# A change to a kernel

A Trainium2 kernel in raw Bass. Each change is traced through the code before it is run; then its result is given, and at the end why.

## The inputs

The reference program's inputs, by name, type and shape:

~~~text
x: float32 [16, 512, 128]
adj: float32 [512, 512]
L0_gnn_alpha_train: float32 [512]
L0_gnn_w: float32 [128, 128]
L0_gnn_d: float32 [128]
L0_gnn_fc_in_w: float32 [128, 128]
L0_gnn_fc_in_b: float32 [128]
L1_gnn_Wg0: float32 [128, 128]
L1_gnn_bg0: float32 [128]
L1_gnn_Wg1: float32 [128, 128]
L1_gnn_bg1: float32 [128]
L1_gnn_Wih: float32 [4, 512, 128]
L1_gnn_Whh: float32 [4, 512, 128]
L1_gnn_bih: float32 [4, 512]
L1_gnn_bhh: float32 [4, 512]
L2_gnn_W1: float32 [256, 128]
L2_gnn_b1: float32 [256]
L2_gnn_g1: float32 [256]
L2_gnn_be1: float32 [256]
L2_gnn_W2: float32 [128, 256]
L2_gnn_b2: float32 [128]
L2_gnn_g2: float32 [128]
L2_gnn_be2: float32 [128]
L3_gnn_W_lin: float32 [128, 128]
L3_gnn_W_val: float32 [128, 128]
L3_gnn_a: float32 [4, 32]
L3_gnn_W_out: float32 [128, 128]
L3_gnn_src: int32 [256]
L3_gnn_dst: int32 [256]
~~~

## The kernel

This version passes the check below. Parts that the changes do not touch are left out, as marked.

~~~python
import math
from contextlib import ExitStack
import concourse.bass as bass
from concourse import mybir
ALU = mybir.AluOpType
ACT = mybir.ActivationFunctionType
AX = mybir.AxisListType
F32 = mybir.dt.float32
F32R = mybir.dt.float32r
I32 = mybir.dt.int32
P = 128
EPS = 1e-5
# ... lines 13 to 17 left out
QB = 4
# ... lines 19 to 51 left out
def phase_operators(nc, sh, d):
    C, D, N = sh.C, sh.D, sh.N
    with ExitStack() as ctx:
# ... lines 55 to 79 left out
        NE = sh.NE
        K = NE // P
        R = sh.R
# ... lines 83 to 98 left out
        weightb = sb("weightb", [P, K, R])
        weights = sb("weights", [R, NE])
# ... lines 101 to 106 left out
        S = {n: sem(n) for n in names}
        a_in = [sem(f"a_in_{c}") for c in range(C)]
        order = ["wT", *(f"LT{j}" for j in range(C)), "R", "L2T0", "R2", "L2T1", "UA", "R34", "L2T2", "R58", "L2T3",
                 "PERM", "SMALL", "TA", "FR03", "FR47", "FR8", "UB", "L3T0", "TB", "V", "UC", "L3T1", "TC", "LG", "UD",
                 "L3T2", "L3T3", "BIAS"]
        at = {n: i for i, n in enumerate(order)}
        his = [n for n in order if n[:2] in ("LT", "L2", "L3") and n != "LG"]
# ... lines 114 to 127 left out
        def _(sp):
# ... lines 129 to 131 left out
            for k, name in enumerate(("src", "dst")):
# ... lines 133 to 135 left out
            for q in range(sh.NB // QB):
# ... lines 137 to 139 left out
                if q == 0:
                    for k, name in enumerate(("src", "dst")):
# ... lines 142 to 148 left out
        def _(pool):
# ... lines 150 to 162 left out
            for k, value in enumerate(sh.const_values):
# ... lines 164 to 171 left out
        def _(act):
# ... lines 173 to 192 left out
            act.activation(sh.lg[:, :], weights[:, :], ACT.Ln, bias=tiny[0:R, 0:1])
        @block.vector
        def _(dve):
# ... lines 196 to 202 left out
            def split(name):
# ... lines 204 to 248 left out
            for j in range(C):
                split(f"LT{j}")
            copy("R", RP[:, 1, :], bank("R")[:, 0:D])
# ... lines 252 to 256 left out
            split("L2T0")
# ... lines 258 to 269 left out
            split("L2T1")
# ... lines 271 to 278 left out
            split("L2T2")
# ... lines 280 to 290 left out
            split("L2T3")
            copy("PERM", ss[:, :, :], bank("PERM").rearrange("p (j e) -> p j e", j=2))
            copy("SMALL", sh.sc[:, :], bank("SMALL")[:, 0:K])
# ... lines 294 to 310 left out
            split("L3T0")
# ... lines 312 to 314 left out
            for k in range(K):
                ins = dve.tensor_scalar(weightb[:, k, :], ones[:, 0:R], weight[:, k:k + 1], None, ALU.mult)
# ... lines 317 to 320 left out
            split("L3T1")
            vectors_turned(2)
            copy("LG", weights[:, :], bank("LG")[0:R, 0:NE])
# ... lines 324 to 329 left out
            split("L3T2")
# ... lines 331 to 333 left out
            split("L3T3")
            copy("BIAS", sh.bias0[:, :, :], bank("BIAS").rearrange("p (c d) -> p c d", d=D))
        @block.tensor
        def _(pe):
            def begin(name, needs=()):
                upto = max([at[name] - 7] + [at[n] + 1 for n in needs])
                if upto > 0:
                    pe.wait_ge(S["dve_tile"], upto)
# ... lines 342 to 387 left out
            begin("R", ["wT"])
            done(pe.matmul(bank("R")[:, 0:D], wTd[:, :], wT[:, :], start=True, stop=True))
            l_power(2, 0)
            r_power("R2", 1, 1, "R")
# ... lines 392 to 421 left out
            for j in range(NCO):
                sizes.setdefault(rows_of(j)[0], []).append(j)
# ... lines 424 to 433 left out
            for k in range(K):
                ins = pe.matmul(bank("LG")[0:R, 0:NE], weightb[:, k, :], perm[:, k, :], start=(k == 0),
# ... lines 436 to 447 left out
class NormBuffers:
# ... lines 449 to 460 left out
    def apply_on_dve(self, dve, n, b, chunks=None, other=None):
        scale, shift = other or (self.scale, self.shift)
        C = self.sh.C
        for c in range(C) if chunks is None else chunks:
# ... lines 465 to 468 left out
def take_over(nc, sh, later):
    C, D, N, NB, J, NE = sh.C, sh.D, sh.N, sh.NB, sh.J, sh.NE
    bn = {}
    at = [-(-sh.region // 32) * 32]
    def room(name, shape, dt=F32, offset=None):
        t = nc.alloc_sbuf_tensor_at("z_" + name, shape, dt, offset=at[0] if offset is None else offset)
        if offset is None:
# ... lines 476 to 478 left out
    first = later - (NB - QB) * row
# ... lines 480 to 501 left out
    assert at[0] <= first
    sh.free_to = first
    sh.consts_at = first - 5120
    sh.hidden = room("hidden", [P, NB, J, N], offset=first)
# ... lines 506 to 511 left out
def phase_main(nc, sh, d):
    C, D, N, NB = sh.C, sh.D, sh.N, sh.NB
    NQ = NB // QB
    I, F, G, O = range(4)
    with ExitStack() as ctx:
# ... lines 517 to 551 left out
        J, K = sh.J, sh.NE // P
# ... lines 553 to 580 left out
        S = {n: sem("m_" + n) for n in names}
# ... lines 582 to 588 left out
        NS = len(steps)
        NF = sum(t > 0 for _, t, _ in steps)
        HS = sum(t < p_ - 1 for p_, t, _ in steps)
        def first_step(p_):
            return next(k for k in range(NS) if steps[k][0] == p_)
        def end_step(p_):
            return max(k for k in range(NS) if steps[k][0] == p_) + 1
# ... lines 596 to 606 left out
        HF = NS - HS
        def hf_before(k):
            return sum(t == p_ - 1 for p_, t, _ in steps[:k])
        def hs_before(k):
            return sum(t < p_ - 1 for p_, t, _ in steps[:k])
        set_tiles = [("A", j) for j in range(C)] + [("rs", 0), ("WI", 2), ("WI", 3), ("WH", 1), ("WH", 2), ("deg", 0), ("WI", 0),
                                                    ("WI", 1), ("WH", 0)]
        NSET = len(set_tiles)
        DEG = set_tiles.index(("deg", 0))
        FIRST_SUMS = set_tiles.index(("rs", 0))
        def turned_before(n):
            return sum(kind in ("A", "WI", "WH") for kind, _ in set_tiles[:n])
        def taps(q, b):
            return [("xt", q, b)] + [("y", q, b, r, c) for r in (1, 2) for c in range(C)]
        def back(q, b):
            return [("b", q, b, c) for c in range(C)] + [("xb", q, b)]
        def giant(kind, q, a):
            return [(kind, q, a, j) for j in (0, 1)] + ([("th", q, a)] if kind == "t" else [])
        def mix(q, b, layer):
            return [("c", q, b, layer, c) for c in range(C)]
        def weigh(q, b, layer):
            return [("v", q, b, layer)] + ([("relu", q, b)] if layer == 0 else [])
        def first_norm(q, a):
            return [("st1", q, a, 0), ("st1", q, a, 1), ("ln1", q, a)]
        def applied(q, b):
            return [("sh1", q, b // 2)] * (b % 2 == 0) + [("ap1", q, b)]
        def split(q, j):
            return [("xs", q, j)]
        def stages(q):
            return [taps(q, 0), split(q, 2), back(q, 0), taps(q, 1), split(q, 3), back(q, 1), giant("t", q, 0),
                    taps(q, 2), giant("s", q, 0), first_norm(q, 0), back(q, 2), applied(q, 0), taps(q, 3),
                    applied(q, 1), split(q, 4), back(q, 3), split(q, 5), giant("t", q, 1), mix(q, 0, 0), mix(q, 1, 0),
                    giant("s", q, 1), weigh(q, 0, 0), first_norm(q, 1), weigh(q, 1, 0), mix(q, 0, 1), applied(q, 2),
                    applied(q, 3), split(q, 6), mix(q, 1, 1), split(q, 7), weigh(q, 0, 1), weigh(q, 1, 1), mix(q, 2, 0),
                    split(q + 1, 0) if q < NQ - 1 else [], mix(q, 3, 0), split(q + 1, 1) if q < NQ - 1 else [],
                    weigh(q, 2, 0), weigh(q, 3, 0), mix(q, 2, 1), mix(q, 3, 1), weigh(q, 2, 1), weigh(q, 3, 1)]
        def norm2(q, b0, b1):
            return [("st2", q, b) for b in range(b0, b1)] + [("ln2", q, b0, b1)]
        def applied2(q, b0, b1):
            return [("sh2", q, b0, b1)] + [("ap2", q, b) for b in range(b0, b1)]
        def aggregated(n):
            return [("a", n, c) for c in range(C)]
        def widened(n):
            return [("w", n, j) for j in range(J)]
        def adjacency():
            return [[("xz", 0), ("dia",), ("at", 0)], [("at", 1), ("ah", 0)], [("ah", 1), ("al", 0), ("at", 2)],
                    [("al", 1), ("at", 3), ("ah", 2)], [("ah", 3), ("wt", 0), ("al", 2)], [("al", 3), ("wt", 1)],
                    [("xz", 1)]]
        def with_adjacency(parts):
            setup, merged = iter(adjacency()), []
            begin_ = parts.index(mix(NQ - 1, 2, 0))
            for n, part in enumerate(parts):
                merged.append(part)
                if n >= begin_ and part:
                    merged.append(next(setup, []))
            return merged + list(setup)
        HELD = 3
        def batch_norm():
            parts = [[("io",)]]
            for n in range(NB - QB - HELD):
                parts += [aggregated(n)] + [[("xz", n + 2)]] + ([widened(n - 1)] if n else [])
                parts += [[("gz", n)]] if n < C else [[("gs", n - C)]] if n < C + K else []
            return parts
        def flat(parts):
            return [item for part in parts for item in part]
        def prologue():
            sets = [("set", n) for n in range(NSET)]
            late = iter(sets[C + 1:])
            parts = [split(0, 0), split(0, 1), taps(0, 0)[:1], sets[0:C], taps(0, 0)[1:], split(0, 2), taps(0, 1),
                     split(0, 3), back(0, 0), [("own", 0)], taps(0, 2), [("own", 1)], back(0, 1), sets[C:C + 1],
                     [next(late)], [("own", 2)], giant("t", 0, 0), taps(0, 3), [("own", 3)],
                     giant("s", 0, 0), first_norm(0, 0), back(0, 2), applied(0, 0), [next(late)]]
            parts += [split(0, 4), applied(0, 1), split(0, 5), back(0, 3), [next(late)], giant("t", 0, 1)]
            rest = stages(0)
            rest = rest[rest.index(giant("t", 0, 1)) + 1:]
            for part in rest:
                parts.append(part)
                if part and part[0][0] in ("v", "s"):
                    parts.append([next(late, None)])
            parts.append(list(late))
            return [item for item in flat(parts) if item is not None] + [("H", 0, 0)]
        WORK = {"xt": 43, "y": 68, "b": 156, "t": 272, "s": 272, "c": 68, "r": 43, "at": 43, "wt": 43, "a": 68, "w": 68}
        def work_of(item):
# ... lines 690 to 695 stand in the diff
        order = prologue()
        for q_ in range(NQ):
# ... lines 698 to 717 stand in the diff
                first_, second_ = halves
                cut_ = next((i + 1 for i, item in enumerate(first_) if item[0] in EVACUATED or item[-1] == C - 1), 0)
                extra = {1: [("r", q_ - 1, 0)], 2: [("r", q_ - 1, 1)], 3: [("r", q_ - 1, 2), ("st2", q_ - 1, 0)],
                         4: [("r", q_ - 1, 3), ("st2", q_ - 1, 1)], 5: [("st2", q_ - 1, 2), ("st2", q_ - 1, 3)],
                         6: [("ln2", q_ - 1, 0, QB)], 7: [("sh2", q_ - 1, 0, QB), ("ap2", q_ - 1, 0)],
                         8: [("ap2", q_ - 1, 1)], 9: [("ap2", q_ - 1, 2)],
                         10: [("ap2", q_ - 1, 3)]}.get(k_, []) if q_ else []
                order += first_[:cut_] + before + first_[cut_:] + [("X", q_, k_)] + second_ + extra + [("L", q_, k_)]
        z_, q_ = NB - QB, NQ - 1
        order += [("r", q_, 0), ("r", q_, 1), ("C", q_, NS - 1)] + aggregated(z_ - 3) + [("xz", z_ - 1)]
        order += norm2(q_, 0, 2) + widened(z_ - 4) + aggregated(z_ - 2) + [("r", q_, 2), ("r", q_, 3)]
        order += applied2(q_, 0, 2) + [("xz", z_)] + widened(z_ - 3) + norm2(q_, 2, 4) + aggregated(z_ - 1)
        order += [("xz", z_ + 1)] + widened(z_ - 2) + widened(z_ - 1) + applied2(q_, 2, 4) + aggregated(z_)
        order += [("xz", z_ + 2)] + aggregated(z_ + 1) + [("xz", z_ + 3)] + widened(z_) + aggregated(z_ + 2)
        order += widened(z_ + 1) + aggregated(z_ + 3) + widened(z_ + 2) + widened(z_ + 3)
        ring, high = {}, {}
        for item_ in order:
            kind_ = item_[0]
            if kind_ in EVACUATED:
                name_ = item_
            elif kind_ == "a" and item_[2] == C - 1:
                name_ = item_[:2]
            elif kind_ in ("y", "c") and item_[4] == C - 1:
                name_ = item_[:4]
            else:
                continue
            ring[name_] = len(ring)
            if kind_ in ("xt", "y", "b", "a", "w") or name_ == ("wt", 0) or kind_ == "c" and item_[3] == 1:
                high[name_] = len(high)
        norms = [item_[1:] for item_ in order if item_[0] == "ln2"]
        mixes = [name for name in ring if name[0] == "c"]
        def mixed(q, b, layer):
            return mixes.index(("c", q, b, layer)) % BABY
        def bank(n):
            return sh.psum[:, 4 + n % 4, :]
        def y_of(q, b):
            return ypair[b % 2 if q == 0 else 0]
        def xs_reader(q, j):
            if j < 2:
                return ring["c", q - 1, QB - 2 + j, 0] if q else None
            return ring["y", q, j - 2, 2] if j < QB + 2 else ring["c", q, j - QB - 2, 0]
        def powers_used(eng):
            eng.wait_ge(S["ring_free"], ring["s", NQ - 1, QB // 2 - 1, 1] + 1)
        def set_target(kind, j, part):
            if kind == "A":
                return AT[part][:, j, :]
            return WI[:, j % 2, part, :, :] if kind == "WI" else WH[:, part, :, :]
        def bank_like(n, kind):
            o = sh.psum[:, n % 4, :]
            return o if kind == "A" else o.rearrange("p (g h) -> p g h", g=4)
        def by_pair(o):
            return o.rearrange("p (c b d) -> p c b d", c=2, b=2)
        def chunks(j):
            return slice(2 * j, 2 * j + 2)
        def pair_rows(q, a):
            n = QB * q + 2 * a
            return slice(n, n + 2)
        block = ctx.enter_context(nc.Block())
        @block.sync
        def _(sp):
            sp.dma_start(Wg0[:, :], d["L1_gnn_Wg0"]).then_inc(S["g_in"], 16)
            sp.dma_start(Wg1, d["L1_gnn_Wg1"]).then_inc(S["g_in"], 16)
            sp.dma_start(bg0, d["L1_gnn_bg0"].rearrange("(o h) -> o h", o=1).broadcast_to([P, D]))\
                .then_inc(S["g_in"], 16)
            sp.dma_start(bg1[:, :], d["L1_gnn_bg1"].rearrange("(h o) -> h o", o=1)).then_inc(S["g_in"], 16)
            sp.dma_start(wih[:, :, :].rearrange("p k (g h) -> p k g h", g=4),
                         d["L1_gnn_Wih"].rearrange("k (g p) h -> p k g h", p=P)).then_inc(S["w_in"], 16)
            sp.dma_start(whh[:, 0:MAX_SKIP - 1, :].rearrange("p k (g h) -> p k g h", g=4),
                         d["L1_gnn_Whh"][1:MAX_SKIP].rearrange("k (g p) h -> p k g h", p=P))\
                .then_inc(S["w_in"], 16)
            sp.dma_start(bi[:, :, :], d["L1_gnn_bih"].rearrange("k (g p) -> p k g", p=P)).then_inc(S["b_in"], 16)
            sp.dma_start(bh[:, :, :], d["L1_gnn_bhh"].rearrange("k (g p) -> p k g", p=P)).then_inc(S["b_in"], 16)
            def spilled(kind, j):
                return spill[j if kind == "WI" else MAX_SKIP + j]
            def slot(kind, j):
                if kind == "WI":
                    return WI[:, j % 2, :, :, :].rearrange("p a g h -> p (a g h)").bitcast(F32)
                return WH[:, :, :, :].rearrange("p a g h -> p (a g h)").bitcast(F32)
            for n, (kind, j) in enumerate(set_tiles):
                if kind == "deg":
# ... lines 798 to 809 left out
            def batch_norm_loads():
# ... lines 811 to 819 left out
                for k, name in enumerate(("W_lin", "W_val", "W_out")):
                    sp.dma_start(bn["aw"][:, k, :], d[f"L3_gnn_{name}"]).then_inc(S["aw_in"], 16)
                for k, name in enumerate(("b", "g", "be")):
# ... lines 823 to 828 left out
            for q in range(NQ):
                sp.wait_ge(gate_mm[O], NS * q + end_step(1))
                load("WI", 2)
                sp.wait_ge(gate_mm[O], NS * q + end_step(2))
                load("WI", 3)
                load("WH", 1)
                sp.wait_ge(gate_mm[O], NS * q + end_step(3))
# ... lines 836 to 840 left out
                if q < NQ - 1:
                    sp.wait_ge(gate_mm[O], NS * q + end_step(4))
# ... lines 843 to 845 left out
        def _(pe):
# ... lines 847 to 974 left out
            def from_input(q, k):
# ... lines 976 to 982 left out
                pe.wait_ge(S["xs_done"], NS * q + k + 1)
                for gate in gates_of(t):
                    per = NF if gate == F else NS
# ... lines 986 to 1001 left out
            for item in order:
# ... lines 1003 to 1032 left out
        def _(act):
# ... lines 1034 to 1043 left out
            def split_x(q, j):
                if xs_reader(q, j) is not None:
# ... lines 1046 to 1077 left out
            def split_h(q, k):
# ... lines 1079 to 1082 left out
                elif t == 0:
                    last = max(i for i in range(k) if steps[i][0] == p_ - 1
                               and (steps[i][2] == s if p_ > 2 else steps[i][2] // 2 == s))
                    act.wait_ge(S["h_done"], HF * q + hf_before(last) + 1)
                wait(act, gate_mm[O], NS * q + k - 1)
                act.activation(like(xh[:, s % 2, :], p_, n), hv, ACT.Copy).then_inc(S["x_hi"], 1)
            def lstm(q, k):
# ... lines 1090 to 1093 left out
                for gate in gates_of(t):
                    per = NF if gate == F else NS
# ... lines 1096 to 1099 left out
                    else:
                        wait(act, S["c_done"], NS * q + k)
# ... lines 1102 to 1104 left out
            def cell_tanh(q, k):
                p_, t, s = steps[k]
                n = view(p_, t, s, q)[1]
                act.wait_ge(S["c_done"], NS * q + k + 1)
# ... lines 1109 to 1139 left out
            for item in order:
# ... lines 1141 to 1178 left out
        def _(dve):
# ... lines 1180 to 1288 left out
            def apply_second(q, b):
                made = next(i for i, (q_, b0, b1) in enumerate(norms) if q_ == q and b0 <= b < b1)
# ... lines 1291 to 1336 left out
            def source_mask(k):
                if k == 0:
                    dve.wait_ge(S["iota_done"], 1)
                dve.tensor_scalar(sh.GsT[:, k, :], bn["iota"][:, :], sh.sc[:, k:k + 1], None, ALU.is_equal)
            def lstm(q, k):
# ... lines 1342 to 1344 left out
                def gate_is_there(gate):
                    per = NF if gate == F else NS
# ... lines 1347 to 1358 left out
            def hidden(q, k):
                p_, t, s = steps[k]
                hv, n = view(p_, t, s, q)
                dve.wait_ge(S["tanh_done"], NS * q + k + 1)
# ... lines 1363 to 1401 left out
            for item in order:
# ... lines 1403 to 1466 left out
        def _(pool):
# ... lines 1468 to 1500 left out
            def split_h(q, k):
                p_, t, s = steps[k]
                hv, n = view(p_, t, s, q)
                pool.wait_ge(S["x_hi"], NS * q + k + 1)
# ... lines 1505 to 1510 left out
            for item in order:
# ... lines 1512 to 1530 left out
def phase_batchnorm(nc, sh, d):
    C, D, N, NB = sh.C, sh.D, sh.N, sh.NB
    NP, NQ = NB // 2, NB // QB
    J = d["L2_gnn_W1"].shape[0] // P
    with ExitStack() as ctx:
# ... lines 1536 to 1541 left out
        R, NE, NH, DH = sh.R, sh.NE, *d["L3_gnn_a"].shape
        ss = sh.ss
        at = [sh.consts_at]
# ... lines 1545 to 1549 left out
        pf, pr = sh.pf, sh.pr = tuple(kept(name, [R, NE]) for name in ("pf", "pr"))
        same = sh.same = kept("same", [P, NE // P, NE])
        wide = sh.wide = kept("wide", [P, 2 * R - NH])
        bsc = sh.bsc = kept("bsc", [P, J + 1])
        bsh = sh.bsh = kept("bsh", [P, J + 1])
        ne = sb("ne", [R, NE])
# ... lines 1556 to 1560 left out
        S = {n: sem("b_" + n) for n in names}
# ... lines 1562 to 1567 left out
        def _(pe):
            def second(i, last):
# ... lines 1570 to 1579 left out
        def _(act):
            def second(i, last):
# ... lines 1582 to 1590 left out
        def _(dve):
# ... lines 1592 to 1606 left out
                    .then_inc(S["bn_done"], 1)
                dve.wait_ge(S["bn_done"], k + 1)
            def second_stats(n):
                dve.wait_ge(S["o_out"], n + 1)
                dve.bn_stats(st2[:, 0, bass.ds(n, 1), :], O2[:, bass.ds(n, 1), :]).then_inc(S["ost_done"], 1)
            def second(i, last):
                for b in range(QB):
                    n = QB * i + b
                    dve.wait_ge(S["o_mm"], n + 1)
                    dve.tensor_scalar(O2[:, bass.ds(n, 1), :], sh.psum[:, 4 + b, :], par2[:, 0, 0:1], None, ALU.add)\
                        .then_inc(S["o_out"], 1)
                    if not isinstance(i, int) or n >= 1:
                        second_stats(n - 1)
            def edge_constants():
                dve.wait_ge(S["wide0"], 1)
                dve.wait_ge(S["acol_in"], 16)
                for h in range(NH):
                    rows = slice(h * DH, (h + 1) * DH)
                    dve.tensor_copy(wide[rows, R - NH + h:R - NH + h + 1], acol[rows, 0:1])
                for k in range(NE // P):
                    dve.tensor_scalar(same[:, k, :], ss[:, 0, :], sh.sc[:, k:k + 1], None, ALU.is_equal)
                link(dve.tensor_tensor(ne[:, 1:NE], ss[0:R, 0, 1:NE], ss[0:R, 0, 0:NE - 1], ALU.not_equal))
                dve.tensor_scalar(pf[:, 1:NE], ne[:, 1:NE], LOWEST, None, ALU.mult)
                dve.tensor_scalar(pr[:, 0:NE - 1], ne[:, 1:NE], LOWEST, None, ALU.mult)
                dve.memset(pf[:, 0:1], LOWEST)
                dve.memset(pr[:, NE - 1:NE], LOWEST)
            batch_norm(list(range(J)), 0)
            edge_constants()
            peeled(dve, NQ, second)
            second_stats(NB - 1)
            dve.wait_ge(S["ost_done"], NB)
            batch_norm([J], 1)
        @block.gpsimd
        def _(pool):
            def batch_norm(cols, k):
                pool.wait_ge(S["bmv_done"], k + 1)
                n = cols.stop - cols.start
                pool.tensor_tensor(bsc[:, cols], bmv[:, cols, 1], sh.const[:, sh.EPS, 0:n], ALU.add).then_inc(S["bve"], 1)
                pool.wait_ge(S["bve"], k + 1)
                pool.tensor_tensor(bsc[:, cols], bsc[:, cols], sh.const[:, sh.ROOT, 0:n], ALU.pow).then_inc(S["brstd"], 1)
            pool.memset(wide[:, :], 0.0).then_inc(S["wide0"], 1)
            batch_norm(slice(0, J), 0)
            batch_norm(slice(J, J + 1), 1)
def phase_attention(nc, sh, d, out):
    C, D, N, NB = sh.C, sh.D, sh.N, sh.NB
    NE = sh.NE
    K = NE // P
    NH, DH = d["L3_gnn_a"].shape
    NQ = NB // QB
    R = sh.R
    AHEAD, BEHIND = 5, 9
    with ExitStack() as ctx:
        sb, sem = allocators(nc, ctx)
        GZ, GsT, WT, lg = sh.GZ, sh.GsT, sh.aWT, sh.lg
        pf, pr, same, wide = sh.pf, sh.pr, sh.same, sh.wide
        UV = sb("aUV", [P, NB, 2 * NE])
        V = UV[:, :, NE:2 * NE].rearrange("p n (k d) -> p n k d", k=K)
        XH = sb("aXH", [P, 2, N], F32R)
        XL = sb("aXL", [P, 2, N], F32R)
        assert nc.sbuf_base <= sh.consts_at
        sb("constants", [P, (sh.free_to - nc.sbuf_base) // 4])
        Z = sb("aZ", [P, QB, N])
        Y = sb("aY", [P, QB, N])
        lr = sb("lr", [P, QB, NE])
        sco = sb("sco", [R, NQ, NE])
        s1 = sb("s1", [R, NQ, NE])
        s2 = sb("s2", [R, NQ, NE])
        exT = sb("exT", [P, NQ, K * R])
        inverse = sb("inverse", [P, NQ, K * R])
        aT = sb("aT", [P, K, NB, NH])
        va = sb("va", [P, QB, K, D])
        vah = sb("vah", [P, QB, K, D], F32R)
        val = sb("val", [P, QB, K, D], F32R)
        norms = [(sb(f"n{k}work", [P, 3, NB * C]), sb(f"n{k}scale", [P, NB * C]), sb(f"n{k}shift", [P, NB * C]))
                 for k in (3, 4)]
        assert nc.sbuf_base <= sh.outputs_at
        O2, tmp = sh.outputs, sh.A
        norm = sh.norm
        names = ("z_done", "pe_dve", "dve_free", "pe_act", "act_free", "sc_mm", "own", "var3", "root3", "shift3",
                 "var4", "root4", "shift4", "x3_dve", "x3_act", "xh_done", "xl_done", "lr_done", "sc_done", "sd_done", "ex_done",
# ... lines 1687 to 1693 stand in the diff
                    ("sh3", 1), ("ap3", 1), ("xs", 1), ("p3", 2), ("T", 3), ("s3", 3)]
        def slot(k):
            t, m = k + AHEAD, k - BEHIND
            g, part = divmod(k - 6, QB)
            softmax = part if 0 <= g < NQ else None
            closing = False
            ready = [i for i, (b0, b1) in enumerate(GROUPS3) if b1 == t and k > 1] + [2] * (k == 0) + [3] * (k == 1)
            items = [("p3", i) for i in ready if i > 2]
            if 0 <= m + 1 < NB:
                items += [("vh", m + 1)]
            if k == 0:
                items += [("z", t)]
            if t + 1 < NB:
                items += [("z", t + 1)]
            if 0 <= k - 2 < NB:
                items += [("lr", k - 2)]
            if softmax == 0:
                items += [("sc", g), ("mx", g), ("df", g)]
            if 0 <= m - 2 < NB:
                items += [("R", m - 2)]
            if 0 <= m + 1 < NB:
                items += [("vl", m + 1)]
            if softmax == 0 and closing:
                items += [("ex", g)]
            if 0 <= m - 2 < NB:
                items += [("s4", m - 2)] + [("v4", i) for i, (b0, b1) in enumerate(GROUPS4) if b1 == m - 1]
            if k < NB:
                items += [("G", k)]
            if k == 0:
                items += [("T", t - 1)]
            if t < NB:
                items += [("T", t)]
            if 4 <= k + 2 < NB:
                items += [("xs", k + 2)]
            if softmax == 0 and not closing:
                items += [("ex", g)]
            if 0 <= k - 1 < NB:
                items += [("U", k - 1)]
            if softmax == 1 and not closing:
                items += [("at", g), ("ec", g)]
            items += [("sh3", i) for i in ready]
            items += [("ap3", n) for n in ((2,), (3, 4))[k] if n < NB] if k < 2 else [("ap3", k + 3)] * (k + 3 < NB)
            if k < 2:
                items += [("xs", k + 2)]
            if k == 0:
                items += [("s3", t - 1), ("v3", 3)]
            if t < NB:
                items += [("s3", t)] + [("v3", i) for i, (b0, b1) in enumerate(GROUPS3) if b1 == t + 1]
            if 0 <= m < NB:
                items += [("S", m)]
            if 0 <= k - 2 < NB:
                items += [("W", k - 2)]
            if softmax == 1 and not closing:
                items += [("dn", g)]
            if 0 <= m - 1 < NB:
                items += [("P", m - 1)]
            if softmax == 0 and closing:
                items += [("at", g), ("ec", g), ("dn", g)]
            if 0 <= m + 2 < NB:
                items += [("va", m + 2)]
            items += [("p4", i) for i, (b0, b1) in enumerate(GROUPS4) if b1 == m - 1]
            for i, (b0, b1) in enumerate(GROUPS4):
                if b1 == m - 2:
                    items += [("sh4", i)]
# ... lines 1758 to 1776 stand in the diff
                dve_ring[item_] = len(dve_ring)
            elif item_[0] in ("G", "U", "S"):
                act_ring[item_] = len(act_ring)
        DVE_BANKS, ACT_BANKS = (0, 1, 6), (2, 3, 4, 5)
        def dve_bank(item):
            return sh.psum[:, DVE_BANKS[dve_ring[item] % len(DVE_BANKS)], :]
        def act_bank(item):
            return sh.psum[:, ACT_BANKS[act_ring[item] % len(ACT_BANKS)], :]
        def xb(n):
            return sh.X[:, :, n, :]
        def by_chunk(ap):
            return ap.rearrange("p (c d) -> p c d", c=C)
        def group_of(groups, n):
            return next(g for g, (b0, b1) in enumerate(groups) if b0 <= n < b1)
        def weighted_low(eng, n):
            eng.wait_ge(S["va_hi"], n + 1)
            if n and low_on_dve(n) != low_on_dve(n - 1):
                eng.wait_ge(S["va_lo"], n)
            low_part(eng, val[:, n % QB, :, :], va[:, n % QB, :, :], vah[:, n % QB, :, :])\
                .then_inc(S["va_lo"], 1)
        block = ctx.enter_context(nc.Block())
        @block.sync
        def _(sp):
            ov = out.rearrange("b (c p) d -> p c b d", p=P)
            done = halved = 0
            for item in order:
                if item[0] == "ap4":
                    n = item[1]
                    done, halved = done + 1, halved + (len(chunks4(n)[0]) > 0)
                    if chunks4(n)[0]:
                        sp.wait_ge(S["x4_dve"], halved)
                    sp.wait_ge(S["x4_act"], done)
                    sp.dma_start(ov[:, :, n, :], sh.X[:, :, n, :]).then_inc(S["stored"], 16)
            sp.wait_ge(S["stored"], 16 * NB)
        @block.tensor
        def _(pe):
            def begin_dve(item):
                n = dve_ring[item]
                wait(pe, S["dve_free"], n - len(DVE_BANKS) + 1)
            def begin_act(item):
                n = act_ring[item]
                wait(pe, S["act_free"], n - len(ACT_BANKS) + 1)
            def turned(n):
                pe.wait_ge(S["z_done"], n + 1)
                begin_dve(("T", n))
                for c in range(C):
                    cols = slice(c * P, (c + 1) * P)
                    ins = pe.transpose(dve_bank(("T", n))[:, cols], tmp[:, n % QB, cols], sh.ident[:, :])
                ins.then_inc(S["pe_dve"], 1)
            def gather(n):
                pe.wait_ge(S["xl_done"], n + 1)
                begin_act(("G", n))
                for c in range(C):
                    cols = slice(c * D, (c + 1) * D)
                    for part in (XH, XL):
                        ins = pe.matmul(act_bank(("G", n)), part[:, n % 2, cols], GZ[:, c, :, :],
                                        start=(c == 0 and part is XH), stop=(c == C - 1 and part is XL))
                ins.then_inc(S["pe_act"], 1)
            def project_edges(n):
                pe.wait_ge(S["act_free"], act_ring["G", n] + 1)
                begin_act(("U", n))
                to = act_bank(("U", n))
                pe.matmul(to[:, 0:NE], WT[:, 0, :], Z[:, n % QB, 0:NE], start=True, stop=True)
                for k in range(K):
                    cols = slice(NE + k * P, NE + (k + 1) * P)
                    ins = pe.matmul(to[:, cols], Z[:, n % QB, cols], WT[:, 1, :], start=True, stop=True)
                ins.then_inc(S["pe_act"], 1)
            def scores(n):
                b = n % QB
                if b == 0:
                    wait(pe, S["sc_done"], n // QB)
                pe.wait_ge(S["lr_done"], n + 1)
                pe.matmul(sh.psum[0:R, 7, 0:NE], wide[:, R - NH - NH * b:2 * R - NH - NH * b], lr[:, b, :],
                          start=(b == 0), stop=(b == QB - 1)).then_inc(S["sc_mm"], 1)
            def attention_turned(g):
                to = dve_bank(("at", g))
                pe.wait_ge(S["ex_done"], g + 1)
                begin_dve(("at", g))
                for k in range(K):
                    ins = pe.transpose(to[:, k * R:(k + 1) * R], s2[:, g, k * P:(k + 1) * P], sh.ident[0:R, 0:R])
                ins.then_inc(S["pe_dve"], 1)
            def denominators(g):
                to = dve_bank(("dn", g))
                pe.wait_ge(S["dve_free"], dve_ring["at", g] + 1)
                begin_dve(("dn", g))
                for k in range(K):
                    for j in range(K):
                        ins = pe.matmul(to[:, k * R:(k + 1) * R], same[:, j, k * P:(k + 1) * P],
                                        exT[:, g, j * R:(j + 1) * R], start=(j == 0), stop=(j == K - 1))
                ins.then_inc(S["pe_dve"], 1)
            def scatter(n):
                pe.wait_ge(S["va_lo"], n + 1)
                begin_act(("S", n))
                for k in range(K):
                    for part in (vah, val):
                        ins = pe.matmul(act_bank(("S", n)), part[:, n % QB, k, :], GsT[:, k, :],
                                        start=(k == 0 and part is vah), stop=(k == K - 1 and part is val))
# ... lines 1874 to 1881 left out
            for kind, n in order:
# ... lines 1883 to 1892 left out
                elif kind == "dn":
# ... lines 1894 to 1899 left out
        def _(act):
# ... lines 1901 to 1916 left out
            def weighted_high(n):
# ... lines 1918 to 1920 left out
                act.activation(vah[:, n % QB, :, :], va[:, n % QB, :, :], ACT.Copy).then_inc(S["va_hi"], 1)
            def apply(n, k, chunks):
                act.wait_ge(S[f"shift{k}"], group_of((GROUPS3, GROUPS4)[k - 3], n) + 1)
# ... lines 1924 to 1928 left out
            for item in order:
# ... lines 1930 to 1940 left out
                elif kind == "ex":
                    exponentials(n)
                elif kind == "vh":
# ... lines 1944 to 1946 left out
                elif kind == "ap4":
                    apply(n, 4, chunks4(n)[1]).then_inc(S["x4_act"], 1)
        @block.vector
        def _(dve):
# ... lines 1951 to 1991 left out
            def exponentials_copied(g):
                dve.wait_ge(S["pe_dve"], dve_ring["at", g] + 1)
                dve.tensor_copy(exT[:, g, :], dve_bank(("at", g))[:, 0:K * R]).then_inc(S["dve_free"], 1)
            def attention(g):
                dve.wait_ge(S["pe_dve"], dve_ring["dn", g] + 1)
                link(dve.reciprocal(inverse[:, g, :], dve_bank(("dn", g))[:, 0:K * R]))
# ... lines 1998 to 2007 left out
            for item in order:
# ... lines 2009 to 2011 left out
                elif kind == "R":
# ... lines 2013 to 2026 left out
                elif kind == "sc":
                    dve.wait_ge(S["sc_mm"], QB * n + QB)
                    dve.tensor_tensor(sco[:, n, :], sh.psum[0:R, 7, 0:NE], lg[:, :], ALU.add).then_inc(S["sc_done"], 1)
                elif kind == "mx":
                    maximum(n)
                elif kind == "df":
                    dve.tensor_tensor(s1[:, n, :], sco[:, n, :], s2[:, n, :], ALU.subtract).then_inc(S["sd_done"], 1)
                elif kind == "ec":
                    exponentials_copied(n)
                elif kind == "dn":
                    attention(n)
                elif kind == "vl" and low_on_dve(n):
                    weighted_low(dve, n)
                elif kind == "s4":
                    ins = row_stats(("P", n))
                    if any(n + 1 == b1 for _, b1 in GROUPS4):
                        link(ins)
                elif kind == "v4":
                    variances(rows_of(GROUPS4, n), norms[1][0]).then_inc(S["var4"], 1)
                elif kind == "sh4":
                    shifts(4, n, rows_of(GROUPS4, n))
                elif kind == "ap4" and chunks4(n)[0]:
                    dve.wait_ge(S["shift4"], group_of(GROUPS4, n) + 1)
                    apply(n, 4, chunks4(n)[0]).then_inc(S["x4_dve"], 1)
        @block.gpsimd
        def _(pool):
# ... lines 2053 to 2058 left out
            def weighted(n):
                pool.wait_ge(S["dve_free"], dve_ring["dn", n // QB] + 1)
                if n >= QB:
                    pool.wait_ge(S["va_lo"], n - QB + 1)
                for k in range(K):
                    ins = pool.tensor_tensor(va[:, n % QB, k, :].rearrange("p (h e) -> p h e", h=NH),
# ... lines 2065 to 2067 left out
            for kind, n in order:
# ... lines 2069 to 2073 left out
                elif kind == "va":
                    weighted(n)
                elif kind == "vl" and not low_on_dve(n):
                    weighted_low(pool, n)
                elif kind == "p4":
                    roots(4, GROUPS4, n)
def diffusion_gnn_stack(nc, out, **d):
    sh = Shared()
    sh.NB, sh.N, sh.D = d["x"].shape
    sh.C = sh.N // P
    assert sh.D == P and sh.NB % QB == 0 and sh.N == 512
    with ExitStack() as ctx:
# ... lines 2086 to 2097 left out
        sh.R = QB * d["L3_gnn_a"].shape[0]
# ... lines 2099 to 2103 left out
        sh.sc = sb("sc", [P, sh.NE // P])
        sh.lg = sb("lg", [sh.R, sh.NE])
# ... lines 2106 to 2136 left out
~~~

## The check

Each version is built for the chip and then run in the instruction-level simulator with its race detector on. The run must end, and the outputs must be finite and agree with the reference within bounds. A version can fail by a data race, a semaphore race, a deadlock, NaN or inf, wrong values, a read of memory that it has not written, or a refusal by the build. The simulator fills memory that was never written with NaN and refuses most reads of bytes that still belong to an earlier tile.

## Change 1, to the kernel above

~~~diff
--- before.py
+++ after.py
@@ -690,6 +690,21 @@
             if item[0] == "v":
                 return 88 if item[3] == 0 else 68
             return WORK.get(item[0], 0)
+        def follows(a, b):
+            if a is None:
+                return False
+            pair_ = a[0], b[0]
+            return pair_ in (("y", "b"), ("b", "t"), ("t", "s"), ("c", "v")) or pair_ == ("v", "c") and b[3] == 1
+        def cuts(filling):
+            places, spent, last, after = [(0, 0, 0)], 0, None, 0
+            for n, item in enumerate(filling):
+                if work_of(item):
+                    if last:
+                        places.append((after, spent, 0 if follows(last, item) else NEAR))
+                    last, after = item, n + 1
+                    spent += work_of(item)
+            return places + [(len(filling), spent, 0)]
+        NEAR = 150
         FILL = {(1, True): 450, (2, True): 700, (2, False): 360, (3, True): 660, (3, False): 430, (4, True): 520,
                 (4, False): 350}
         EVACUATED = ("xt", "b", "t", "s", "v", "r", "at", "wt", "w")
@@ -698,20 +713,19 @@
             filling = flat(stages(q_ + 1)) if q_ < NQ - 1 else flat(batch_norm())
             if q_ == NQ - 2:
                 filling = flat(with_adjacency(stages(q_ + 1)))
-            at_, spent, goal = 0, 0, 0
+            places = cuts(filling)
+            at_, goal = 0, 0
             scale_ = sum(map(work_of, filling)) / sum(FILL[p_, t_ == 0] for p_, t_, _ in steps)
             for k_ in range(NS):
                 p_, t_, _ = steps[k_]
                 halves = []
                 for part_ in (0.5, 1.0) if t_ else (1.0, 1.0):
                     upto = goal + FILL[p_, t_ == 0] * scale_ * part_
-                    now = []
-                    while at_ < len(filling) and (spent + work_of(filling[at_]) / 2 <= upto or work_of(filling[at_]) == 0
-                                                  or k_ == NS - 1 and part_ == 1.0):
-                        spent += work_of(filling[at_])
-                        now.append(filling[at_])
-                        at_ += 1
-                    halves.append(now)
+                    to_ = min((place for place in places if place[0] >= at_), key=lambda place: abs(place[1] - upto) + place[2])[0]
+                    if k_ == NS - 1 and part_ == 1.0:
+                        to_ = len(filling)
+                    halves.append(filling[at_:to_])
+                    at_ = to_
                 goal += FILL[p_, t_ == 0] * scale_
                 before = [("C", q_, k_ - 1)] if k_ else [("C", q_ - 1, NS - 1)] if q_ else []
                 before += [("H", q_, k_ + 1)] if k_ < NS - 1 else [("H", q_ + 1, 0)] if q_ < NQ - 1 else []
@@ -1687,7 +1701,7 @@
                  "soft", "va_done", "va_hi", "va_lo", "x4_dve", "x4_act", "stored")
         S = {n: sem("a_" + n) for n in names}
         GROUPS3 = [(0, 1), (1, 2), (2, 3)] + [(b, min(b + 2, NB)) for b in range(3, NB, 2)]
-        GROUPS4 = [(0, 4), (4, 8), (8, 12), (12, 14), (14, 15), (15, 16)]
+        GROUPS4 = [(0, 4), (4, 7), (7, 9), (9, 11), (11, 13), (13, 15), (15, 16)]
         def first_part():
             return [("z", 0), ("z", 1), ("T", 0), ("z", 2), ("s3", 0), ("v3", 0), ("p3", 0), ("T", 1), ("z", 3), ("s3", 1),
                     ("v3", 1), ("p3", 1), ("T", 2), ("z", 4), ("sh3", 0), ("ap3", 0), ("xs", 0), ("s3", 2), ("v3", 2),
@@ -1758,19 +1772,31 @@
                 if b0 <= m - 2 - (b1 - b0) < b1:
                     items += [("ap4", m - 2 - (b1 - b0))]
             return items
+        def drain():
+            first = [("vh", 10), ("sc", 3), ("mx", 3), ("df", 3), ("S", 9), ("vl", 10), ("S", 10), ("ex", 3), ("va", 11),
+                     ("R", 7), ("at", 3), ("vh", 11), ("ec", 3), ("vl", 11), ("sh4", 1), ("dn", 3), ("va", 12)]
+            weighted = [("P", 8), ("ap4", 4), ("P", 9), ("s4", 7), ("R", 8), ("vh", 12), ("S", 11), ("R", 9), ("vl", 12),
+                        ("va", 13), ("s4", 8), ("v4", 2), ("P", 10), ("p4", 2), ("S", 12), ("vh", 13), ("s4", 9), ("R", 10),
+                        ("vl", 13), ("va", 14), ("ap4", 5), ("P", 11), ("S", 13), ("vh", 14), ("s4", 10), ("R", 11),
+                        ("vl", 14), ("va", 15), ("v4", 3), ("p4", 3), ("P", 12), ("sh4", 2), ("ap4", 6), ("S", 14),
+                        ("vh", 15), ("s4", 11), ("R", 12), ("vl", 15)]
+            last = [("P", 13), ("ap4", 7), ("S", 15), ("s4", 12), ("v4", 4), ("p4", 4), ("R", 13), ("sh4", 3), ("ap4", 8),
+                    ("P", 14), ("s4", 13), ("ap4", 9), ("R", 14), ("P", 15), ("s4", 14), ("v4", 5), ("p4", 5), ("sh4", 4),
+                    ("R", 15), ("ap4", 10), ("s4", 15), ("v4", 6), ("p4", 6), ("ap4", 11), ("ap4", 12), ("sh4", 5),
+                    ("ap4", 13), ("ap4", 14), ("sh4", 6), ("ap4", 15)]
+            return first + weighted + last
         order = first_part()
-        for k_ in range(NB + BEHIND + 5):
+        for k_ in range(NB + 2):
             order += slot(k_)
-        for g_, (b0_, b1_) in enumerate(GROUPS4):
-            order += [item for item in [("sh4", g_)] + [("ap4", b) for b in range(b0_, b1_)] if item not in order]
+        order += drain()
         def chunks3(n):
             split = C // 2 if n < 3 else C - 1 if 5 < n < 11 else 1
             return range(0, split), range(split, C)
         def chunks4(n):
-            split = C // 2 if n >= NB // 2 else 0
+            split = 0 if n < QB else 1 if n < NB - 2 else C // 2
             return range(0, split), range(split, C)
         def low_on_dve(n):
-            return n >= NB - BEHIND + 1
+            return n >= NB - QB
         dve_ring, act_ring = {}, {}
         for item_ in order:
             if item_[0] in ("T", "at", "dn", "P"):
~~~

### Trace

1. Hunks, in order.
   - `follows`, `cuts` and `NEAR` are new: candidate cut places in the main phase's `filling`.
   - The step loop picks `to_` from `places` instead of accumulating `now`. This moves `X`, `C`, `H` and `L` items relative to the filling in `order`.
   - `GROUPS4` becomes seven groups. It feeds `v4`, `p4`, `sh4`, `ap4`, `group_of` and the semaphores `var4`, `root4`, `shift4`.
   - `drain()` replaces slots 18 to 29 of the attention phase, and the fallback that appended missing `sh4`/`ap4` items is removed.
   - `chunks4` and `low_on_dve` change the engine split for `x4_dve`, `x4_act` and `va_lo`.

2. Does the new cutting lose or repeat filling items? Each half takes `filling[at_:to_]` and then sets `at_ = to_`. Candidates satisfy `place[0] >= at_`, and `(len(filling), spent, 0)` is always among them, so `min` never sees an empty list. At `k_ == NS - 1` with `part_ == 1.0`, `to_ = len(filling)`. The pieces are contiguous and complete. `NEAR` is assigned before `cuts` is called. No item is lost.

3. Can a moved cut break a bank count? `ring` and `high` are built by walking the finished `order`, and PE, ACT, DVE and Pool each have their own `for item in order`. The numbering therefore follows the new sequence. Whether a particular `X` now stands before an item it needs depends on wait lines that are largely left out, so this is undecided.

4. Size of the attention phase: the last group is `(15, 16)` and `drain` names batches up to 15, so NB = 16, NQ = 4, AHEAD = 5, BEHIND = 9. `for k_ in range(NB + 2)` runs k = 0 to 17. At k = 17, m = 8.

5. Coverage of the forward items: `G` is emitted to 15 at k = 15, `U` to 15 at k = 16, and `lr` and `W` to 15 at k = 17. The softmax of g = 3 would start at k = 18, and `drain` carries `("sc", 3)`, `mx`, `df`, `ex`, `at`, `ec` and `dn` for 3. Complete.

6. Coverage of the trailing items, with slot 17 against `drain`.
   - `vh` and `vl` reach m + 1 = 9; drain has 10 to 15.
   - `S` reaches 8; drain has 9 to 15.
   - `P` reaches 7; drain has 8 to 15.
   - `va` reaches 10; drain has 11 to 15.
   - `R` and `s4` reach m - 2 = 6; drain has 7 to 15 of each.

   These match one for one.

7. Group items: `v4` needs `b1 == m - 1`, so group 0 comes at m = 5 and group 1 (b1 = 7) at m = 8, after `s4` 6. `p4` does the same. `sh4` needs `b1 == m - 2`: group 0 at m = 6, while group 1 would be m = 9, beyond the slots; drain has `("sh4", 1)` to `("sh4", 6)`. Drain has `v4` and `p4` for 2 to 6. Each `v4` follows the last `s4` of its group: `s4` 8 before `v4` 2, 10 before 3, 12 before 4, 14 before 5, 15 before 6. All groups are present.

8. Is every `ap4` present? The slot line is `if b0 <= m - 2 - (b1 - b0) < b1`, inside the group loop. For group (0, 4) the item is `ap4` m - 6:
   - m = 6 (k = 15) gives 0.
   - m = 7 (k = 16) gives 1.
   - m = 8 (k = 17) gives 2.
   - m = 9 would give 3, but that is k = 18, which no longer runs.

   For group (4, 7) at m = 8 the value is 3, and `4 <= 3` is false. For (7, 9) it is 4 against 7, and the later groups fail too. The slots therefore give only batches 0, 1 and 2.

9. Does `drain` supply batch 3? `first` has no `ap4` at all. `weighted` has 4, 5 and 6. `last` has 7, 8, 9, 10, 11, 12, 13, 14 and 15. `first_part` has only `ap3` items. `("ap4", 3)` occurs nowhere. Previously the line `if item not in order` would have appended any missing item; that loop is removed.

10. Consequence on the sync queue: its loop is `for item in order: if item[0] == "ap4"`, with one `sp.dma_start(...).then_inc(S["stored"], 16)` per item. Fifteen items give 15 × 16 = 240. The loop ends with `sp.wait_ge(S["stored"], 16 * NB)`, that is 256. `stored` is incremented on no other printed line, and the Trainium skill's DMA page has a DMA add its full count of 16 at completion, so 240 is the ceiling. The wait cannot be met, and row 3 of `out` is also never written.

11. Do the other counts for `ap4` stay consistent? `done` and `halved` are counted along the same `order`. `chunks4` gives an empty DVE part for n < 4, `range(0, 1)` for 4 to 13 and `range(0, 2)` for 14 and 15; both the DVE branch and the SP branch test `chunks4(n)[0]`. With item 3 absent on all queues, these waits still pair, so nothing stalls before the final one.

12. Remaining order in `drain`: each `ap4` follows its group's `sh4` (4 after `sh4` 1; 6 and 7 around `sh4` 2, where 6 belongs to group 1; 8 after `sh4` 3; 11 after `sh4` 4; 13 after `sh4` 5; 15 after `sh4` 6). `va` 12 follows `dn` 3, as `weighted` needs. `low_on_dve` now starts at 12, and the change of engine is covered by `eng.wait_ge(S["va_lo"], n)`. Whether `R` or `s4` frees a `P` bank stands in left-out lines, so `s4` 7 standing after `dn` 3 cannot be judged for `dve_free`.

13. Weighing: the certain fault is the missing `("ap4", 3)`. It holds on every schedule and leaves the sync queue waiting for 256 with 240 available. The unwritten output row would only matter if the run ended, and it cannot. The undecided places in steps 3 and 12 are only possibilities. The forecast is a hang at the final `stored` wait.

Verdict before the run: it deadlocks (chance of passing: 3 in 100).

### Result

The version deadlocked.

~~~text
DeadlockException: Deadlock detected!
simulate(): machine quiescent with 5 timeline(s) still parked — deadlock:
  The program has branches, so an instruction said to be still to come may never run.
  Core 0: SP is stuck at I-12486 (UnconditionalBranch, just after kernel.py:1835): a_stored (Sem239) is 240 and must be >= 256. Everything found on this core that adds to it has run; SP I-10806 (DMACopy, kernel.py:1835) is the last in program order.
  Core 0: PE is stuck at I-12494 (EventSemaphore, just after kernel.py:1906): barrier_Pool_Activation_PE_DVE_SP_release (Sem97) is 0 and must be >= 1. PL I-12501 (EventSemaphore) would add 4, but comes 1 instruction after I-12500, where PL is stuck.
  Core 0: DVE is stuck at I-12496 (EventSemaphore, just after kernel.py:2031): barrier_Pool_Activation_PE_DVE_SP_release (Sem97) is 0 and must be >= 1. PL I-12501 (EventSemaphore) would add 4, but comes 1 instruction after I-12500, where PL is stuck.
  Core 0: ACT is stuck at I-12492 (EventSemaphore, just after kernel.py:1952): barrier_Pool_Activation_PE_DVE_SP_release (Sem97) is 0 and must be >= 1. PL I-12501 (EventSemaphore) would add 4, but comes 1 instruction after I-12500, where PL is stuck.
  Core 0: PL is stuck at I-12500 (EventSemaphore, just after kernel.py:2083): barrier_Pool_Activation_PE_DVE_SP_gather (Sem96) is 3 and must be >= 4. SP I-12497 (Drain, just after kernel.py:1835) would add 1, but comes 1 instruction after I-12486, where SP is stuck.
~~~

## Trying a fix

Steps 8 to 10 found this fault: SP parked with `a_stored` at 240 against 256 is the missing `("ap4", 3)`. The other four engines only await SP's barrier. A repair must supply that item once, after `sh4` 0 and before `("ap4", 4)`; `first` does so.

~~~diff
--- before.py
+++ after.py
@@ -1775,5 +1775,6 @@
         def drain():
             first = [("vh", 10), ("sc", 3), ("mx", 3), ("df", 3), ("S", 9), ("vl", 10), ("S", 10), ("ex", 3), ("va", 11),
-                     ("R", 7), ("at", 3), ("vh", 11), ("ec", 3), ("vl", 11), ("sh4", 1), ("dn", 3), ("va", 12)]
+                     ("R", 7), ("at", 3), ("vh", 11), ("ap4", 3), ("ec", 3), ("vl", 11), ("sh4", 1), ("dn", 3),
+                     ("va", 12)]
             weighted = [("P", 8), ("ap4", 4), ("P", 9), ("s4", 7), ("R", 8), ("vh", 12), ("S", 11), ("R", 9), ("vl", 12),
                         ("va", 13), ("s4", 8), ("v4", 2), ("P", 10), ("p4", 2), ("S", 12), ("vh", 13), ("s4", 9), ("R", 10),
~~~

SP now issues sixteen stores, so `stored` reaches 256. `chunks4(3)` has an empty first part, so only ACT applies batch 3; its `shift4` wait for group 0 is met by `sh4` 0 in slot 15. No bank is taken, and the other four engines had already run to the barrier. A race or wrong values that the hang hid, perhaps from the moved cuts, remain possible but less likely. Chance of passing: 91 in 100.

The patched version passed the check.

The run confirms that the added item closes the fault; the cuts, groups and engine split passed only together, and the patched version was not run on a chip. The patch cures it: batch 3 is now applied and stored, and nothing of the change is given up. "before `("ap4", 4)`" is too strict: by the printed waits any place after `("sh4", 0)` would do, even behind batch 4, since SP and ACT count along the same `order`; the body of ACT's `apply` is left out.

## Why change 1 failed

The rule is arithmetic in the code: SP's closing wait asks for one store per batch, and SP issues one store per `ap4` item, so `order` has to hold all NB of them. Before the change the slots ran to k = 29, and the loop with `if item not in order` appended any `sh4` or `ap4` still missing. A chip would hang too: the Trainium skill's DMA page gives each store 16, so the wait cannot be met.

The trace in hindsight. The forecast was right, by the true cause, and steps 8 to 10 decided it.

Step 12 has one false detail and one misleading one. It puts batches 6 and 7 "around `sh4` 2", but in `drain` both stand after `("sh4", 2)`; batch 6 needs only `("sh4", 1)`, which is earlier still. Its "8 after `sh4` 3" is true of the list but is not the pair that matters: batch 8 lies in `(7, 9)`, group 2, so its own item is `("sh4", 2)`. That also precedes it, so the order stands.

Steps 3 and 12 left the placement of `X` and `dve_free` open because of left-out lines. The failing run got as far as the final wait on SP, and the patched version passed with the same cuts and otherwise the same `drain` order, so the simulator shows no fault there.

To carry over. When a generated schedule's tail is replaced by a hand-written list and its catch-all for missing items is removed, list every item of each kind across both parts and compare the counts with the semaphore waits that rest on them, the final one included.
